# A change to a kernel

A Trainium2 kernel in raw Bass for eight cores. Each change is traced through the code before it is run; then its result is given, and at the end why.

## The inputs

From the reference program:

~~~python
kernel_name = 'mk_conv_preact_d2_conv_nchw96_61ad1a'
~~~

The reference program's inputs, by name, type and shape, before any split over the cores:

~~~text
x: float32 [2, 96, 96, 96]
L0_conv_W_in: float32 [96, 384]
L0_conv_b_in: float32 [384]
L0_conv_w_dw: float32 [192, 1, 3, 3]
L0_conv_b_dw: float32 [192]
L0_conv_A_log: float32 [768, 16]
L0_conv_Dp: float32 [768]
L0_conv_W_x: float32 [768, 38]
L0_conv_W_delta: float32 [6, 768]
L0_conv_b_delta: float32 [768]
L0_conv_ln_g: float32 [192]
L0_conv_ln_b: float32 [192]
L0_conv_W_out: float32 [192, 96]
L1_conv_xw: float32 [256, 96]
L1_conv_xb: float32 [256]
L1_conv_bcw: float32 [512, 96]
L1_conv_bcb: float32 [512]
L1_conv_dw: float32 [256, 96]
L1_conv_db: float32 [256]
L1_conv_yw: float32 [256, 256]
L1_conv_yb: float32 [256]
L1_conv_mw: float32 [256, 1024]
L1_conv_mb: float32 [256]
L1_conv_gw: float32 [256, 1024]
L1_conv_gb: float32 [256]
L1_conv_ow: float32 [96, 256]
L1_conv_ob: float32 [96]
~~~

## The kernel

This version passes the check below. Parts that the changes do not touch are left out, as marked.

~~~python
from contextlib import ExitStack
import concourse.bass as bass
from concourse import mybir
F32, F32R = mybir.dt.float32, mybir.dt.float32r
ALU = mybir.AluOpType
ACT = mybir.ActivationFunctionType
C, H, W = 96, 96, 96
L = H * W
D = 192
N = 16
EPS = 1e-5
BATCHES, CORES = 2, 8
QUARTERS = CORES // BATCHES
R4 = 4 * W
NR = L // R4
HH = H // 2
PW = W + 2
XR = 5
XB = (HH + 2) // XR
Z_EARLY = 3
SET_AT = {NR // 2 - 5: 0, NR // 2 - 2: 1}
T = 512
TB = T // 128
NCH = L // T
KT = 4 * D // 128
# ... lines 26 to 40 left out
SC_RING = 12
H_RING, DBU_RING = 3, 3
LAT = 256
NPASS = LAT // 128
NDIR = 4
DIRS = (0, 2, 1, 3)
SW = 2 * R4
NS = L // SW
HRING, CRING = 6, 2
LQ = L // QUARTERS
PIECES = 6
TM = LQ // PIECES
# ... lines 53 to 59 stand in the diff
    ctx = ExitStack()
    with ctx:
        def sb(name, shape):
            return ctx.enter_context(nc.sbuf_tensor(name, shape, F32))
        def sem(name):
            return ctx.enter_context(nc.semaphore(name))
# ... lines 66 to 72 left out
        mf_d = nc.dram_tensor("mf_d", [128, 8 * 2 * LAT], F32).ap()
        cst = sb("cst", [128, K_END])
# ... lines 75 to 79 left out
        one = cst[:, K_ONE:K_ONE + 1]
        picked = ctx.enter_context(nc.sbuf_tensor("picked", [128, 2 * NDIR * PIECES], mybir.dt.uint32))
        wz = sb("wz", [C, D])
        wzs = sb("wzs", [C, D])
        bzs = sb("bzs", [128, 2])
        taps = sb("taps", [128, 2, 9])
        vec = sb("vec", [128, 8])
        wx = sb("wx", [128, 2, 3, XC])
        wdl = sb("wdl", [97, KT * 128])
        aneg = sb("aneg", [128, N * KT])
        dps = sb("dps", [128, 2, 4])
        dsum = sb("dsum", [128, 2])
# ... lines 92 to 96 left out
        gn = sb("gn", [C, 8])
        b1t = sb("b1t", [128, 8])
        b1s = sb("b1s", [128, 8])
        nb1 = sb("nb1", [128, 2])
        zero = sb("zero", [128, 1])
        ybt = sb("ybt", [128, 2])
        bmt = sb("bmt", [128, 4])
# ... lines 104 to 109 stand in the diff
            out_ = []
            for n in sizes:
                out_.append(arena[:, at:at + n])
                at += n
            assert at <= ARENA, at
            return out_
        def part_at(name, at, shape):
            return nc.alloc_sbuf_tensor_at(name, shape, F32R, offset=arena_at + 4 * at).ap()
        (xr,) = lay(0, [L])
        xr = xr[0:C, :]
        p_xp, p_wa, p_wi, p_x2, p_ac, p_us, p_z = lay(L, [PW * PW, 9 * 128, D, 2 * (HH + 2) * PW, 2 * HH * W, 2 * R4, 4 * T])
        p_wa = p_wa[0:C + 1, :].rearrange("p (t d) -> p t d", t=9)
        p_xp = p_xp[0:C + 1, :].rearrange("p (h w) -> p h w", w=PW)
        p_wi = p_wi[0:C + 1, :]
        p_x2 = p_x2.rearrange("p (s h w) -> p s h w", s=2, w=PW)
# ... lines 125 to 137 stand in the diff
        taps_hi, taps_lo = (part_at(f"taps_{i}", at_taps + i * 9 * 128, [C + 1, 9, 128]) for i in range(2))
        assert at_taps + 2 * 9 * 128 <= ARENA
        (dt, du, dbu, h, bb, ab, uu, ee, ww, ll, xd, ys, sc) = lay(0, [
# ... lines 141 to 154 left out
        o_sq = o_sq.rearrange("p (q j t) -> p q j t", q=2, j=2)
        o_n = o_n.rearrange("p (q j t) -> p q j t", q=N_RING, j=2)
        o_g, o_z = (v.rearrange("p (q j t) -> p q j t", q=q, j=2) for v, q in ((o_g, G_RING), (o_z, LATE_RING)))
# ... lines 158 to 168 stand in the diff
        m_w = m_w.rearrange("p (k m) -> p k m", k=8)
        w_hi, w_lo = (part_at(f"w_{i}", at_first + (1 + i) * WEIGHTS, [128, 8, 2 * LAT]) for i in range(2))
        late = lay(0, [PIECE] * (PIECES + 2 * YRING - 4))
        *x_early, y_early = (v.rearrange("p (k t) -> p k t", k=NDIR) for v in early)
        late = [v.rearrange("p (k t) -> p k t", k=NDIR) for v in late]
# ... lines 174 to 183 left out
        c_hi, c_lo = (part_at(f"c_{i}", at_first + 2 * PIECE + i * LAT, [C, LAT]) for i in range(2))
        assert 2 * PIECE + 2 * LAT <= WEIGHTS
        bank = [ctx.enter_context(nc.psum_tensor(f"bank{i}", [128, T], F32)) for i in range(8)]
        P, DA, Y, MIX = bank[0:2], bank[2:4], bank[4:7], bank[7]
        WB = bank[6:8]
# ... lines 189 to 200 stand in the diff
        stats_mean = sem("stats_mean")
        group_psum = sem("group_psum")
        group_spread = sem("group_spread")
        group_deviation = sem("group_deviation")
        z_weights = sem("z_weights")
# ... lines 206 to 210 left out
        conv_weights_in = sem("conv_weights_in")
        conv_weights_ready = sem("conv_weights_ready")
        pads_zeroed = sem("pads_zeroed")
        edge_in = sem("edge_in")
        padded_ready = sem("padded_ready")
# ... lines 216 to 227 left out
        A_exped = sem("A_exped")
# ... lines 229 to 274 left out
        l1_psum = sem("l1_psum")
        l1_gate = sem("l1_gate")
        l1_bgate = sem("l1_bgate")
        l1_v = sem("l1_v")
# ... lines 279 to 306 left out
        def wait(eng, semaphore, count):
            if count > 0:
                eng.wait_ge(semaphore, count)
# ... lines 310 to 337 left out
        scans += [(1, d, s) for s in range(NS) for d in range(1, NDIR)]
        turn_of = {scan: n for n, scan in enumerate(scans)}
        first_half = turn_of[0, NDIR - 1, NS - 1] + 1
        copies = [scan for scan in scans if scan[1] >= 2]
        copy_of = {scan: n for n, scan in enumerate(copies)}
# ... lines 343 to 348 stand in the diff
            for turn in range(NCH + LAST_LAG):
                for lag, stage in stages:
                    if 0 <= turn - lag < NCH:
                        stage(turn - lag)
        LOADS = 18
# ... lines 354 to 373 stand in the diff
                    base = (2 * way + g) * D
                    loads.append((wx[:, g, 2 * way, :], wxp[base:base + 128, :]))
                    loads.append((wx[64 * way:64 * way + 64, g, 1, :], wxp[base + 128:base + D, :]))
# ... lines 377 to 386 stand in the diff
                sp.dma_start(z_d[0:128, at], p_z[:, c % 2, 0, :]).then_inc(z_stored[c % 2], 16)
                sp.dma_start(z_d[128:D, at], p_z[0:64, c % 2, 1, :]).then_inc(z_stored[c % 2], 16)
            def store_set(set_):
                if set_ == 0:
                    sp.wait_ge(sets_silu, 2)
                    for half in range(2):
                        sp.dma_start(u_d[128:D, half * HH * W:(half + 1) * HH * W],
                                     p_ac[64 * half:64 * half + 64, 0, :, :].rearrange("p h w -> p (h w)")) \
                            .then_inc(sets_stored, 16)
                else:
                    for half in range(2):
                        sp.wait_ge(sets_silu, 3 + half)
# ... lines 399 to 406 stand in the diff
                for q in range(2):
                    r = r2 * 2 + q
                    for c in z_with(r):
                        store_z(c)
                    sp.wait_ge(silu_done, r + 1)
# ... lines 412 to 418 stand in the diff
            for q in range(2):
                sp.wait_ge(z_stored[q], 32 * NCH // 2)
            barrier(sp, 0)
            def load_u(m):
# ... lines 423 to 425 left out
                for to, of in ((u[:, 0, :], u_d[0:128, fwd]), (u[0:64, 1, :], u_d[128:D, fwd]),
                               (u[:, 2, :], u_d[0:128, bwd]), (u[64:128, 3, :], u_d[128:D, bwd])):
                    sp.dma_start(to, of).then_inc(u_in[m % 2], 16)
# ... lines 429 to 431 left out
            def store_y(c):
# ... lines 433 to 436 left out
                sp.dma_start(yf_d[128:D, at], ys[0:64, 2, :]).then_inc(y_stored, 16)
                sp.dma_start(yb_d[128:D, at], ys[64:128, 2, :]).then_inc(y_stored, 16)
# ... lines 439 to 456 left out
            def load_sums(c):
                at, q = bass.ds(post[c] * T, T), in_slot(c)
                wait(sp, post_sum, 2 * (c - IN_RING + 1))
                if post[c] in (0, NCH - 1):
                    sp.wait_ge(y_stored, 64 * NCH)
                back = bass.ds(L - T - post[c] * T, T)
                for i, (of, where) in enumerate(((u_d, at), (yf_d, at), (yb_d, back))):
                    sp.dma_start(o_in[:, q, i, 0, :], of[0:128, where]).then_inc(post_in[q], 16)
                    sp.dma_start(o_in[0:64, q, i, 1, :], of[128:D, where]).then_inc(post_in[q], 16)
            sp.wait_ge(y_stored, 64 * (NCH - 1))
            sp.wait_ge(du_ready, KT * NCH)
            sp.wait_ge(xdbl_psum, NCH)
# ... lines 469 to 474 left out
            def load_late(c):
                at, late = bass.ds(post[c] * T, T), c % LATE_RING
                wait(sp, post_gated, 2 * (c - LATE_RING + 1))
                sp.dma_start(o_z[:, late, 0, :], z_d[0:128, at]).then_inc(post_z_in[late], 16)
                sp.dma_start(o_z[0:64, late, 1, :], z_d[128:D, at]).then_inc(post_z_in[late], 16)
                sp.dma_start(xr[:, at], x[0, :, at]).then_inc(post_z_in[late], 16)
# ... lines 481 to 493 stand in the diff
                sp.wait_ge(l1_stored[q], len(scans) // HRING * 16)
            barrier(sp, 3)
# ... lines 496 to 501 left out
        def _(pool):
            pool.memset(p_xp, 0.0).then_inc(pads_zeroed, 1)
            pool.wait_ge(taps_high, 1)
            pool.tensor_tensor(taps_lo, p_wa, taps_hi.bitcast(F32), ALU.subtract).then_inc(taps_split, 1)
# ... lines 506 to 511 left out
            def times_u(m, i):
                pool.wait_ge(dt_ready, KT * m + i + 1)
                wait(pool, dBu_ready, N * (m - 1))
                pool.tensor_tensor(du[:, m % 2, i, :], dt[:, m % 2, i, :], u_of(m, i), ALU.mult).then_inc(du_ready, 1)
# ... lines 516 to 555 left out
            def gather(to, rows, column, arrived):
                numbers = bass.IndirectOffsetOnAxis(ap=picked[0:to.shape[0], column:column + 1], axis=0)
                pool.indirect_dma_start(to, None, rows, numbers).then_inc(arrived, 16)
            def gather_states(ct, s):
                wait(pool, y_split, 2 * NDIR * (s - YRING + 1))
# ... lines 561 to 563 left out
            for q in range(HRING):
                pool.wait_ge(l1_stored[q], 16 * len(range(q, first_half, HRING)))
                wait(pool, x1_columns_stored[q % 2], 16 * (NR // 2))
# ... lines 567 to 574 left out
            for s in range(1, PIECES):
                gather_first_half(s)
                gather_states(1, s)
# ... lines 578 to 586 stand in the diff
            def group_std(i):
                act.wait_ge(group_psum, 2 * i + 2)
# ... lines 589 to 594 stand in the diff
                for j, n_ in halves:
                    act.activation(p_z[0:n_, c % 2, j, :], ZP[c % 2][j][0:n_, :], ACT.Silu, bias=bzs[0:n_, j:j + 1]) \
                        .then_inc(z_silu, 1)
            def silu_set(set_):
                for half in range(2):
# ... lines 600 to 620 stand in the diff
                    if r2 * 2 + q + 1 < NR // 2:
                        high_rows(r2 * 2 + q + 1)
                    for c in z_with(r2 * 2 + q):
                        silu_z(c)
                    wait(act, u_stored[q], 16 * r2)
                    act.wait_ge(conv_psum, r2 * 2 + q + 1)
                    act.activation(p_us[:, q, :], bank[q][:, 0:R4], ACT.Silu, bias=vec[:, 6:7]).then_inc(silu_done, 1)
# ... lines 628 to 630 left out
            def copy_xdbl(m):
# ... lines 632 to 634 left out
                act.copy(xd[0:XC, :], MIX[0:XC, :]).then_inc(xdbl_copied, 1)
            def reverse_rest(m):
                act.wait_ge(u_in[m % 2], 64 * (m // 2 + 1))
                act.copy(uu[64:128, m % 2, 1, :], uu[64:128, m % 2, 3, ::-1]).then_inc(u_reversed, 1)
            def copy_c(m):
# ... lines 640 to 642 left out
                act.copy(cct[:, m % 3, :, :], turned).then_inc(C_turned, 1)
# ... lines 644 to 713 left out
            def one_over_deviation(c):
                act.wait_ge(post_var, c + 1)
                wait(act, post_norm, 2 * (c - 1))
                act.activation(o_rs[:, c % 2, :], bank[2 + c % 2][:, :], ACT.Ln, bias=eps).then_inc(post_ln, 1)
                act.wait_ge(post_ln, c + 1)
                act.activation(o_rs[:, c % 2, :], o_rs[:, c % 2, :], ACT.Exp, scale=-0.5).then_inc(post_rstd, 1)
            def scale_norm(c):
                wait(act, post_out, c - N_RING + 1)
                for j, n_ in halves:
                    act.wait_ge(post_norm, 2 * c + j + 1)
                    act.activation(o_n[0:n_, c % N_RING, j, :], o_g[0:n_, c % G_RING, j, :], ACT.Identity,
                                   bias=vec[0:n_, 4 + j:5 + j], scale=vec[0:n_, 2 + j:3 + j]).then_inc(post_scaled, 1)
# ... lines 726 to 731 left out
            def gates(ct, r):
                i, at = ct * NR + r, slice(r * R4, (r + 1) * R4)
                psum = bank[i % 2 * 3]
                act.wait_ge(l1_psum, 3 * i + 1)
                act.activation(l_a[ct][:, at], psum[:, 0:R4], ACT.Sigmoid, bias=nb1[:, ct:ct + 1], scale=-1.0)
                wait(act, l1_bgate, i - 1)
                act.activation(l_sg[:, i % 2, :], psum[:, 0:R4], ACT.Sigmoid, bias=b1s[:, ct:ct + 1]).then_inc(l1_gate, 1)
            def copy_columns(ct, d, s):
                n = copy_of[ct, d, s]
                act.wait_ge(l1_v, (ct + 1) * NR)
                act.wait_ge(l1_gate, (ct + 1) * NR)
                if n >= CRING:
# ... lines 744 to 759 stand in the diff
            act.wait_ge(merge_weights_in, 16)
            for i in range(2 * NDIR):
                act.copy(w_hi[:, i, :], m_w[:, i, :]).then_inc(weight_high, 1)
            act.wait_ge(weight_split, 2 * NDIR)
            act.copy(c_hi, c_weights).then_inc(c_weight_high, 1)
            def high_x(m):
                act.wait_ge(merge_x1_in[m], 16 * NDIR)
                wait(act, merge_c_psum, 2 * NDIR * m)
                act.copy(x_hi, m_x[m]).then_inc(x1_high, 1)
            high_x(0)
            barrier(act, 3)
            def high_part(m):
                wait(act, merge_psum, 4 * (m - 1))
                for n, (ct, k) in enumerate(parts):
                    act.wait_ge(merge_y, 2 * NDIR * m + n + 1)
                    act.copy(y_hi[m % 2][:, n, :], m_y[ct][m % YRING][:, k, :]).then_inc(y_high, 1)
            high_part(0)
            for m in range(PIECES):
# ... lines 778 to 780 left out
                for j in range(2):
                    act.wait_ge(merge_psum, 4 * m + 2 * j + 1)
                    wait(act, merge_prod, 2 * (m - 1) + j + 1)
                    act.activation(m_g[:, j, :], bank[2 * j][:, 0:TM], ACT.Sigmoid, bias=bmf[:, 2 + j:3 + j]) \
                        .then_inc(merge_gate, 1)
# ... lines 786 to 802 stand in the diff
                dve.bn_aggr(mv[:, :], bnst[:, :]).then_inc(stats_mean, 1)
                dve.wait_ge(group_psum, 2 * i + 1)
                dve.tensor_copy(gn[:, 0:1], WB[0][0:C, 0:1])
                dve.drain()
                dve.tensor_tensor(gn[:, 1:2], mv[:, 0:1], gn[:, 0:1], ALU.subtract)
                dve.drain()
# ... lines 809 to 811 left out
                dve.reciprocal(gn[:, 3:4], gn[:, 5:6])
                dve.drain()
                dve.scalar_tensor_tensor(gn[:, 4:5], gn[:, 0:1], -1.0, gn[:, 3:4], ALU.mult, ALU.mult)
                dve.drain()
# ... lines 816 to 841 stand in the diff
                    for half in range(2):
                        r0, n_ = half * HH // 2, HH // 2
                        rows = p_ac[:, set_, r0:r0 + n_, :]
                        moved = p_x2[:, set_, r0 + tap // 3:r0 + tap // 3 + n_, tap % 3:tap % 3 + W]
                        if tap == 0:
                            dve.tensor_scalar(rows, moved, taps[:, set_, 0:1], None, ALU.mult).then_inc(tap_added, 1)
                        else:
# ... lines 849 to 854 stand in the diff
            dve.memset(carry[:, :, :], 0.0).then_inc(carry_zeroed, 1)
            dve.wait_ge(carry_zeroed, 1)
# ... lines 857 to 864 left out
            def scan(g, k):
# ... lines 866 to 871 left out
                dve.tensor_tensor_scan(h[:, g % H_RING, k, :], DA[k % 2][:, :], dbu[:, g % DBU_RING, k, :], carry[:, n, k:k + 1],
                                       ALU.mult, ALU.add).then_inc(scanned, 1)
# ... lines 874 to 916 left out
            def inputs(ct, r):
# ... lines 918 to 925 left out
                dve.scalar_tensor_tensor(l_v[ct][:, at], x_psum[:, 0:R4], b1s[:, 2 + ct:3 + ct],
                                         l_t[:, i % 2, :], ALU.add, ALU.mult).then_inc(l1_v, 1)
            def scan(ct, d, s):
                n, at = turn_of[ct, d, s], slice(s * SW, (s + 1) * SW)
                before = turn_of[ct, d, s - 1] if s else None
                wait(dve, l1_stored[n % HRING], 16 * (n // HRING))
                wait(dve, l1_scanned, max(n - 1, before + 1 if s else 0))
                start = l_h[:, before % HRING, SW - 1:SW] if s else zero[:, :]
                if d < 2:
                    dve.wait_ge(l1_v, ct * NR + 2 * (s + 1) if d == 0 else (ct + 1) * NR)
# ... lines 936 to 940 left out
                dve.tensor_tensor_scan(l_h[:, n % HRING, :], a, v, start, ALU.mult, ALU.add).then_inc(l1_scanned, 1)
# ... lines 942 to 946 left out
            dve.wait_ge(x1_columns_copied, NR)
# ... lines 948 to 952 left out
                scan(1, 0, s)
                scan(0, 3, s)
# ... lines 955 to 960 stand in the diff
                    .then_inc(weight_split, 1)
            dve.wait_ge(c_weight_high, 1)
            dve.tensor_tensor(c_lo, c_weights, c_hi.bitcast(F32), ALU.subtract).then_inc(c_weight_split, 1)
            def low_x(m):
                dve.wait_ge(x1_high, m + 1)
                wait(dve, merge_c_psum, 2 * NDIR * m)
# ... lines 967 to 969 left out
            def low_part(m, n):
                ct, k = parts[n]
                dve.wait_ge(y_high, 2 * NDIR * m + n + 1)
                dve.tensor_tensor(y_lo[m % 2][:, n, :], m_y[ct][m % YRING][:, k, :], y_hi[m % 2][:, n, :].bitcast(F32),
                                  ALU.subtract).then_inc(y_split, 1)
            def times_c(m):
                for n, (ct, k) in enumerate(parts):
                    y, use = m_y[ct][m % YRING][:, k, :], 2 * NDIR * m + n
                    dve.wait_ge(merge_in[ct][m], 16 * NDIR)
                    dve.wait_ge(merge_c_psum, use + 1)
                    dve.scalar_tensor_tensor(y, bank[5 + use % 3][:, 0:TM], b1s[:, 6 + ct:7 + ct], y,
                                             ALU.add, ALU.mult).then_inc(merge_y, 1)
# ... lines 982 to 985 left out
            def close(m):
                dve.wait_ge(merge_out_psum, m + 1)
                x_ = m_x[m][:, 0, :]
                dve.scalar_tensor_tensor(x_, bank[4][0:C, 0:TM], obt[:, 0:1], x_, ALU.add, ALU.add).then_inc(merge_out, 1)
            times_c(0)
            for m in range(PIECES):
# ... lines 992 to 996 left out
                for j in range(2):
                    dve.wait_ge(merge_gate, 2 * m + j + 1)
                    dve.wait_ge(merge_psum, 4 * m + 2 * j + 2)
                    dve.scalar_tensor_tensor(m_p[:, j, :], bank[2 * j + 1][:, 0:TM], bmf[:, j:j + 1], m_g[:, j, :],
                                             ALU.add, ALU.mult).then_inc(merge_prod, 1)
            close(PIECES - 1)
# ... lines 1003 to 1028 stand in the diff
            pe.matmul(WB[1][0:64, 1:2], wz[:, 128:D], gn[:, 4:5], start=True, stop=True).then_inc(z_bias_psum, 1)
            def project_z(c):
                pe.wait_ge(z_bias, 1)
                wait(pe, z_silu, 2 * (c - 1))
# ... lines 1033 to 1044 stand in the diff
                if i < XB:
                    for half in range(2):
                        at = half * HH + row
                        mm = pe.matmul(bank[2 + i % 2][64 * half:64 * half + 64, 0:XR * PW], p_wi[:, 128:D],
                                       p_xp[:, at:at + XR, :].rearrange("p h w -> p (h w)"), start=True, stop=True)
                else:
# ... lines 1051 to 1058 stand in the diff
                    for c in z_with(r):
                        project_z(c)
                    wait(pe, silu_done, r - 1)
                    pe.wait_ge(rows_split, r + 1)
                    for tap in range(9):
                        hi, lo = taps_hi[:, tap, :], taps_lo[:, tap, :]
                        xh, xl = (v[q][:, tap // 3:tap // 3 + 4, tap % 3:tap % 3 + W] for v in (x_rows_hi, x_rows_lo))
                        for i, (w, x_) in enumerate(((hi, xh), (hi, xl), (lo, xh))):
                            mm = pe.matmul(bank[q][:, 0:R4], w, x_, start=(tap + i == 0), stop=(tap == 8 and i == 2))
                    mm.then_inc(conv_psum, 1)
            barrier(pe, 0)
            def xdbl(m):
# ... lines 1071 to 1075 left out
                pe.matmul(o, wx[:, 0, 2, :], u[:, 2, ::-1], start=False, stop=True).then_inc(xdbl_psum, 1)
            def turn_c(m):
                pe.wait_ge(xdbl_copied, m + 1)
                for b in range(TB):
                    mm = pe.transpose(MIX[:, b * C:(b + 1) * C], xd[0:C, b * 128:(b + 1) * 128], cst[0:C, K_ID:K_ID + C])
                mm.then_inc(C_turned_psum, 1)
# ... lines 1082 to 1092 left out
            def turn_h(g, b):
# ... lines 1094 to 1096 left out
                for k in range(KT):
                    to = P[b % 2][:, k // 2 * 128:(k // 2 + 1) * 128]
                    mm = turn(to, h[:, g % H_RING, k, at], k == 0)
                mm.then_inc(h_turned, 1)
            def add_block(g, b):
# ... lines 1102 to 1104 left out
                for pair in range(PAIRS):
                    if n == 0 and b == 0:
                        wait(pe, y_copied, PAIRS * (c - 1) + pair + 1 if c else 0)
                    mm = turn(Y[pair][:, b * 128:(b + 1) * 128], sc[:, use % SC_RING, pair * 128:(pair + 1) * 128],
# ... lines 1109 to 1135 left out
            def mean(c):
                pe.wait_ge(post_sum, 2 * (c + 1))
                wait(pe, post_centred, 2 * (c - 1))
                over_channels(bank[c % 2][:, :], ones, o_g[:, c % G_RING]).then_inc(post_mean, 1)
            def variance(c):
                pe.wait_ge(post_square, 2 * (c + 1))
                wait(pe, post_ln, c - 1)
                over_channels(bank[2 + c % 2][:, :], ones, o_sq[:, c % 2]).then_inc(post_var, 1)
            def project_out(c):
                pe.wait_ge(post_gated, 2 * (c + 1))
                wait(pe, x1_ready, c - 1)
                over_channels(bank[4 + c % 2][0:C, :], w_out, o_n[:, c % N_RING]).then_inc(post_out, 1)
            turns([(MEAN, mean), (VAR, variance), (OUT, project_out)])
            barrier(pe, 2)
            group_norm(1)
            pe.wait_ge(l1_weights_scaled, 1)
            def gate_bias():
# ... lines 1153 to 1163 stand in the diff
                        w = 2 * part + ct
                        pe.matmul(bank[i % 2 * 3 + j][:, 0:R4], l_w[:, w * 128:(w + 1) * 128],
                                  xr[:, r * R4:(r + 1) * R4], start=True, stop=True).then_inc(l1_psum, 1)
            barrier(pe, 3)
            pe.wait_ge(weight_split, 2 * NDIR)
            pe.wait_ge(c_weight_split, 1)
            def project_c(m, first, last):
                pe.wait_ge(x1_split, m + 1)
                for n in range(first, last):
# ... lines 1173 to 1177 left out
                    for i, (w, x_) in enumerate(((hi, xh), (hi, xl), (lo, xh))):
                        mm = pe.matmul(bank[5 + use % 3][:, 0:TM], w, x_, start=(i == 0), stop=(i == 2))
                    mm.then_inc(merge_c_psum, 1)
            def mix(m, j):
                wait(pe, merge_prod if j % 2 else merge_gate, 2 * (m - 1) + j // 2 + 1)
                col = (LAT if j % 2 == 0 else 0) + (j // 2) * 128
                for n, (ct, k) in enumerate(parts):
                    hi, lo = (w[:, 2 * k + ct, col:col + 128] for w in (w_hi, w_lo))
                    yh, yl = y_hi[m % 2][:, n, :], y_lo[m % 2][:, n, :]
                    if j == 0:
                        pe.wait_ge(y_split, 2 * NDIR * m + n + 1)
                    for i, (w, y) in enumerate(((hi, yh), (hi, yl), (lo, yh))):
                        mm = pe.matmul(bank[j][:, 0:TM], w, y, start=(n + i == 0), stop=(n == 2 * NDIR - 1 and i == 2))
                mm.then_inc(merge_psum, 1)
            def project(m):
                pe.wait_ge(merge_prod, 2 * m + 2)
                wait(pe, merge_out, m)
                for j in range(2):
                    mm = pe.matmul(bank[4][0:C, 0:TM], owt[:, j, :], m_p[:, j, :], start=(j == 0), stop=(j == 1))
                mm.then_inc(merge_out_psum, 1)
# ... lines 1198 to 1208 left out
def kernel(**inputs):
# ... lines 1210 to 1222 left out
    wx = v["L0_conv_W_x"]
# ... lines 1224 to 1227 left out
    const = np.zeros((128, K_END), f)
# ... lines 1229 to 1236 left out
    inner = np.zeros((PW, PW), f)
# ... lines 1238 to 1244 left out
    wdw = v["L0_conv_w_dw"].reshape(D, 9)
# ... lines 1246 to 1249 left out
        "v192": np.concatenate([tiles(a, 2) for a in (bz, v["L0_conv_ln_g"], v["L0_conv_ln_b"])] + [bdw], 1),
# ... lines 1251 to 1258 left out
        "yb": tiles(v["L1_conv_yb"], 2),
# ... lines 1260 to 1285 left out
~~~

## The check

Each version is built for the chip and then run in the instruction-level simulator with its race detector on. The run must end, and the outputs must be finite and agree with the reference within bounds. A version can fail by a data race, a semaphore race, a deadlock, NaN or inf, wrong values, a read of memory that it has not written, or a refusal by the build. The simulator fills memory that was never written with NaN and refuses most reads of bytes that still belong to an earlier tile.

## Change 1, to the kernel above

~~~diff
--- before.py
+++ after.py
@@ -53,7 +53,9 @@
 YRING = 3
 K_ID, K_REV, K_GM, K_MEAN, K_EPS, K_ONE = 0, 128, 256, 256 + C, 384 + C, 385 + C
 K_END = K_ONE + 1
-ARENA = 48000
+ARENA = 48896
+IMAGE_PIECES = 6
+FOLD_AT = 5
 ENGINES = 5
 def vmamba_then_s6(nc, x, win, wdw, wdv, v192, wxp, alog, dp, wdel, wout, w1, b1, yw, yb, wt, bm, ow, ob, const, inner,
                    pick, out):
@@ -104,6 +106,7 @@
         bmf = sb("bmf", [128, 4])
         owt = sb("owt", [128, 2, C])
         obt = sb("obt", [C, 1])
+        l_yw = sb("l_yw", [128, 2, LAT])
         arena = sb("arena", [128, ARENA])
         arena_at = nc.sbuf_base - 4 * ARENA
         def lay(at, sizes):
@@ -125,13 +128,8 @@
         p_ac = p_ac.rearrange("p (s h w) -> p s h w", s=2, w=W)
         p_us = p_us.rearrange("p (q t) -> p q t", q=2)
         p_z = p_z.rearrange("p (q j t) -> p q j t", q=2, j=2)
-        p_wt, p_yw = lay(L + PW * PW + 9 * 128 + D, [8 * 512, 2 * LAT])
-        (p_mf,) = lay(ARENA - 8 * 512, [8 * 512])
-        p_wb = p_us.rearrange("p q t -> p (q t)")[:, 0:512]
-        p_wt, p_mf = (v.rearrange("p (k m) -> p k m", k=8) for v in (p_wt, p_mf))
-        p_yw = p_yw.rearrange("p (k m) -> p k m", k=2)
         step = 6 * PW + 4
-        at_rows = ARENA - 8 * 512 - 1904
+        at_rows = 42000
         at_taps = at_rows + 4 * step
         x_rows_hi = [part_at(f"x_rows_hi_{q}", at_rows + q * step, [C + 1, 6, PW]) for q in range(2)]
         x_rows_lo = [part_at(f"x_rows_lo_{q}", at_rows + (2 + q) * step, [C + 1, 6, PW]) for q in range(2)]
@@ -158,11 +156,13 @@
         second, l_0 = lay(0, [2 * L, 2 * L])
         l_av = [v.rearrange("p (i l) -> p i l", i=2) for v in (l_0, second)]
         l_a, l_v = (l_av[0][:, 0, :], l_av[1][:, 1, :]), (l_av[0][:, 1, :], l_av[1][:, 0, :])
-        l_w, l_sg, l_t, l_h, l_cp, l_x = lay(4 * L, [8 * 128, 2 * R4, 2 * R4, HRING * SW, CRING * 2 * SW, 2 * R4])
+        l_w, l_sg, l_t, l_h, l_cp, l_x, l_wt = lay(
+            4 * L, [8 * 128, 2 * R4, 2 * R4, HRING * SW, CRING * 2 * SW, 2 * R4, 2 * 2 * LAT])
         l_sg, l_t, l_x = (v.rearrange("p (q t) -> p q t", q=2) for v in (l_sg, l_t, l_x))
         l_h = l_h.rearrange("p (q t) -> p q t", q=HRING)
         l_cp = l_cp.rearrange("p (q i t) -> p q i t", q=CRING, i=2)
         l_w, l_x = l_w[0:C, :], l_x[0:C]
+        l_wt = l_wt.rearrange("p (k m) -> p k m", k=2)
         PIECE, WEIGHTS = NDIR * TM, 8 * 2 * LAT
         at_first, at_tail = 2 * L, 4 * L + 8 * 128
         m_w, _, _, *early = lay(at_first, [WEIGHTS] * 3 + [PIECE] * 4)
@@ -189,12 +189,12 @@
         ZP = (bank[4:6], bank[6:8])
         phase_done = sem("phase_done")
         weights_in = sem("weights_in")
-        merge_parts_in = [sem(f"merge_parts_in_{half}") for half in range(2)]
+        yw_in = sem("yw_in")
+        merge_part_in = sem("merge_part_in")
         norm_weights_in = sem("norm_weights_in")
-        image_in = [sem(f"image_in_{half}") for half in range(2)]
+        image_in = [sem(f"image_in_{i}") for i in range(IMAGE_PIECES)]
         merge_weight_psum = sem("merge_weight_psum")
         merge_weight_copied = sem("merge_weight_copied")
-        merge_bias_step = sem("merge_bias_step")
         merge_bias_psum = sem("merge_bias_psum")
         merge_bias = sem("merge_bias")
         merge_weight_stored = sem("merge_weight_stored")
@@ -343,6 +343,10 @@
         parts = [(ct, k) for ct in range(NPASS) for k in range(NDIR)]
         halves = ((0, 128), (1, 64))
         post = [*range(1, NCH - 1), 0, NCH - 1]
+        def fold_round(d):
+            return 1 + FOLD_AT * d
+        def fold_turn(d):
+            return NS + 4 * (fold_round(d) // 2) + 9
         def in_slot(c):
             return IN_RING - 1 - c % IN_RING
         def turns(stages):
@@ -354,20 +358,15 @@
         block = ctx.enter_context(nc.Block())
         @block.sync
         def _(sp):
-            sp.dma_start(ybt[:, :], yb).then_inc(merge_parts_in[0], 16)
-            sp.dma_start(p_yw, yw.rearrange("(k p) m -> p k m", p=128)).then_inc(merge_parts_in[0], 16)
-            for half, arrived in enumerate(merge_parts_in):
-                part = wt[half * 2 * LAT:(half + 1) * 2 * LAT, :]
-                sp.dma_start(p_wt[:, 4 * half:4 * half + 4, :], part.rearrange("(k p) m -> p k m", p=128)).then_inc(arrived, 16)
-            for half, arrived in enumerate(image_in):
-                at = bass.ds(half * L // 2, L // 2)
+            for i, arrived in enumerate(image_in):
+                at = bass.ds(i * L // IMAGE_PIECES, L // IMAGE_PIECES)
                 sp.dma_start(xr[:, at], x[0, :, at]).then_inc(arrived, 16)
-            for to, of in ((cst[:, :], const), (aneg[:, :], alog), (vec[:, :], v192), (wz[:, :], win[0:C, D:2 * D])):
-                sp.dma_start(to, of).then_inc(norm_weights_in, 16)
+            sp.wait_ge(pads_zeroed, 1)
+            sp.dma_start(p_xp[C:C + 1, :, :], inner.rearrange("o (h w) -> o h w", w=PW)).then_inc(edge_in, 16)
             loads = [
                 (dps[:, :, :], dp), (wdl[:, :], wdel), (wo[0:128, 0, :], wout[0:128, :]), (wo[0:64, 1, :], wout[128:D, :]),
                 (b1t[:, :], b1), (bmt[:, :], bm), (owt[:, :, :], ow.rearrange("(k p) c -> p k c", p=128)),
-                (obt[:, :], ob), (taps[:, :, :], wdv), (picked[:, :], pick),
+                (obt[:, :], ob), (ybt[:, :], yb), (picked[:, :], pick),
             ]
             for g in range(2):
                 for way in range(2):
@@ -377,10 +376,6 @@
             assert len(loads) == LOADS
             for to, of in loads:
                 sp.dma_start(to, of).then_inc(weights_in, 16)
-            sp.dma_start(p_wa, wdw[:, 0:128].unsqueeze(0).broadcast_to([C + 1, 9, 128])).then_inc(conv_weights_in, 16)
-            sp.dma_start(p_wi, win[:, 0:D]).then_inc(conv_weights_in, 16)
-            sp.wait_ge(pads_zeroed, 1)
-            sp.dma_start(p_xp[C:C + 1, :, :], inner.rearrange("o (h w) -> o h w", w=PW)).then_inc(edge_in, 16)
             def store_z(c):
                 at = bass.ds(c * T, T)
                 sp.wait_ge(z_silu, 2 * (c + 1))
@@ -399,8 +394,6 @@
                         rows = slice(half * HH // 2, (half + 1) * HH // 2)
                         sp.dma_start(u_d[0:128, (HH + half * HH // 2) * W:(HH + (half + 1) * HH // 2) * W],
                                      p_ac[:, 1, rows, :].rearrange("p h w -> p (h w)")).then_inc(sets_stored, 16)
-            sp.wait_ge(merge_weight_copied, 8)
-            sp.dma_start(mf_d, p_mf.rearrange("p k m -> p (k m)")).then_inc(merge_weight_stored, 16)
             for c in range(Z_EARLY):
                 store_z(c)
             for r2 in range(NR // 4):
@@ -412,7 +405,6 @@
                     sp.dma_start(u_d[0:128, bass.ds(r * R4, R4)], p_us[:, q, :]).then_inc(u_stored[q], 16)
                     if r in SET_AT:
                         store_set(SET_AT[r])
-            sp.wait_ge(merge_weight_stored, 16)
             sp.wait_ge(sets_stored, 64)
             for q in range(2):
                 sp.wait_ge(u_stored[q], 16 * NR // 4)
@@ -481,13 +473,29 @@
             turns([(ADD, load_later_sums), (LATE, load_late)])
             sp.dma_start(l_w, w1).then_inc(l1_weights_in, 16)
             barrier(sp, 2)
+            def load_merge_part(d):
+                part = wt[d * LAT:(d + 1) * LAT, :].rearrange("(k p) m -> p k m", p=128)
+                wait(sp, merge_weight_stored, 16 * d)
+                sp.dma_start(l_wt, part).then_inc(merge_part_in, 16)
+            def store_merge_part(d):
+                sp.wait_ge(merge_weight_copied, 2 * (d + 1))
+                sp.dma_start(mf_d[:, 2 * d * 2 * LAT:(2 * d + 2) * 2 * LAT], l_wt.rearrange("p k m -> p (k m)")) \
+                    .then_inc(merge_weight_stored, 16)
             sp.dma_start(x1_d[0], xr).then_inc(x1_stored, 16)
+            sp.dma_start(l_yw[:, :, :], yw.rearrange("(k p) m -> p k m", p=128)).then_inc(yw_in, 16)
+            load_merge_part(0)
             for n, (ct, d, s) in enumerate(scans):
+                for part in range(NDIR):
+                    if n == fold_turn(part):
+                        store_merge_part(part)
+                    if n == fold_turn(part) + 2 and part + 1 < NDIR:
+                        load_merge_part(part + 1)
                 for r in range(2 * n, 2 * n + 2) if n < NS else ():
                     sp.wait_ge(x1_columns_copied, r + 1)
                     sp.dma_start(x1_d[1, :, r * R4:(r + 1) * R4], l_x[:, r % 2, :]).then_inc(x1_columns_stored[r % 2], 16)
                 sp.wait_ge(l1_scanned, n + 1)
                 if n + 1 == first_half:
+                    sp.wait_ge(merge_weight_stored, 16 * NDIR)
                     sp.dma_start(m_w.rearrange("p k m -> p (k m)"), mf_d).then_inc(merge_weights_in, 16)
                 sp.dma_start(h_d[ct][DIRS[d], :, s * SW:(s + 1) * SW], l_h[:, n % HRING, :]).then_inc(l1_stored[n % HRING], 16)
             for q in range(HRING):
@@ -578,9 +586,11 @@
             barrier(pool, 4)
         @block.scalar
         def _(act):
-            for i in range(8):
-                act.wait_ge(merge_weight_psum, i + 1)
-                act.copy(p_mf[:, i, :], bank[i % 4][:, :]).then_inc(merge_weight_copied, 1)
+            for to, of in ((cst[:, :], const), (vec[:, :], v192), (wz[:, :], win[0:C, D:2 * D]), (aneg[:, :], alog)):
+                act.dma_start(to, of).then_inc(norm_weights_in, 16)
+            act.dma_start(p_wi, win[:, 0:D]).then_inc(conv_weights_in, 16)
+            act.dma_start(taps[:, :, :], wdv).then_inc(conv_weights_in, 16)
+            act.dma_start(p_wa, wdw[:, 0:128].unsqueeze(0).broadcast_to([C + 1, 9, 128])).then_inc(conv_weights_in, 16)
             act.wait_ge(norm_weights_in, 64)
             act.activation(aneg[:, :], aneg[:, :], ACT.Exp).then_inc(A_exped, 1)
             act.preload_act_table(ACT.Sqrt)
@@ -589,6 +599,12 @@
                 act.activation(gn[:, 5:6], WB[0][0:C, 1:2], ACT.Sqrt, bias=eps[0:C, :]).then_inc(group_deviation, 1)
             group_std(0)
             act.preload_act_table(ACT.Silu)
+            act.wait_ge(z_weights, 1)
+            act.wait_ge(pads_zeroed, 1)
+            for i in range(IMAGE_PIECES // 2, IMAGE_PIECES):
+                act.wait_ge(image_in[i], 16)
+            act.activation(p_xp[0:C, HH + 1:H + 1, 1:W + 1], xr[:, HH * W:L].rearrange("c (h w) -> c h w", w=W), ACT.Identity,
+                           scale=gn[:, 3:4], bias=gn[:, 4:5]).then_inc(padded_ready, 1)
             def silu_z(c):
                 act.wait_ge(z_psum, c + 1)
                 wait(act, z_stored[c % 2], 32 * (c // 2))
@@ -600,21 +616,23 @@
                     act.wait_ge(tap_added, set_ * 18 + 17 + half)
                     rows = p_ac[:, set_, half * HH // 2:(half + 1) * HH // 2, :]
                     act.activation(rows, rows, ACT.Silu, bias=vec[:, 7 - set_:8 - set_]).then_inc(sets_silu, 1)
-            for c in range(Z_EARLY):
-                silu_z(c)
             def high_rows(r):
                 wait(act, conv_psum, r - 1)
                 act.copy(x_rows_hi[r % 2], conv_rows(r)).then_inc(rows_high, 1)
-            act.wait_ge(merge_bias_psum, 1)
-            for i in range(2 * XB):
+            def copy_projection(i):
                 act.wait_ge(projection_psum, i + 1)
                 act.copy(p_x2[:, i // XB, i % XB * XR:(i % XB + 1) * XR, :],
                          bank[2 + i % 2][:, 0:XR * PW].rearrange("p (h w) -> p h w", w=PW)).then_inc(projection_copied, 1)
+            for i in range(XB):
+                copy_projection(i)
+            for c in range(Z_EARLY):
+                silu_z(c)
             act.wait_ge(conv_weights_ready, 1)
-            act.wait_ge(merge_weight_stored, 16)
             act.copy(taps_hi, p_wa).then_inc(taps_high, 1)
+            for i in range(XB, 2 * XB):
+                copy_projection(i)
             act.wait_ge(edge_in, 16)
-            act.wait_ge(padded_ready, 1)
+            act.wait_ge(padded_ready, 2)
             high_rows(0)
             for r2 in range(NR // 4):
                 for q in range(2):
@@ -744,16 +762,24 @@
                     act.wait_ge(l1_scanned, turn_of[copies[n - CRING]] + 1)
                 act.copy(l_cp[:, n % CRING, :, :].rearrange("p i (w h) -> p i w h", h=H),
                          columns(l_av[ct], s, SW // H, d == 3)).then_inc(l1_columns_copied, 1)
+            def copy_merge_part(r):
+                for d in range(NDIR):
+                    if r == fold_round(d):
+                        for ct in range(NPASS):
+                            act.wait_ge(merge_weight_psum, d + 1)
+                            act.copy(l_wt[:, ct, :], bank[6 + ct][:, :]).then_inc(merge_weight_copied, 1)
             for r in range(NR):
                 gates(0, r)
             gates(1, 0)
             gates(1, 1)
+            copy_merge_part(1)
             for s in range(NS):
                 copy_columns(0, 2, s)
                 copy_columns(0, 3, s)
                 for r in range(2 * s + 2, 2 * s + 4):
                     if r < NR:
                         gates(1, r)
+                        copy_merge_part(r)
             for s in range(NS):
                 for d in (2, 3):
                     copy_columns(1, d, s)
@@ -786,17 +812,9 @@
             barrier(act, 4)
         @block.vector
         def _(dve):
-            dve.wait_ge(merge_parts_in[0], 48)
-            dve.tensor_scalar(p_wb, p_wt[:, 0, :], ybt[:, 0:1], None, ALU.mult).then_inc(merge_bias_step, 1)
-            for k in range(1, 8):
-                dve.wait_ge(merge_bias_step, k)
-                if k == 4:
-                    dve.wait_ge(merge_parts_in[1], 16)
-                dve.scalar_tensor_tensor(p_wb, p_wt[:, k, :], ybt[:, k % 2:k % 2 + 1], p_wb, ALU.mult, ALU.add) \
-                    .then_inc(merge_bias_step, 1)
-            for half in range(2):
-                dve.wait_ge(image_in[half], 16)
-                for c in range(half * NCH // 2, (half + 1) * NCH // 2):
+            for i in range(IMAGE_PIECES):
+                dve.wait_ge(image_in[i], 16)
+                for c in range(i * NCH // IMAGE_PIECES, (i + 1) * NCH // IMAGE_PIECES):
                     dve.bn_stats(bnst[:, 6 * c:6 * c + 6], xr[:, c * T:(c + 1) * T])
             def group_norm(i):
                 dve.drain()
@@ -816,26 +834,16 @@
             dve.wait_ge(norm_weights_in, 64)
             group_norm(0)
             dve.tensor_scalar(wzs[:, :], wz[:, :], gn[:, 3:4], None, ALU.mult).then_inc(z_weights, 1)
+            dve.wait_ge(pads_zeroed, 1)
+            dve.tensor_scalar(p_xp[0:C, 1:HH + 1, 1:W + 1], xr[:, 0:HH * W].rearrange("c (h w) -> c h w", w=W), gn[:, 3:4],
+                              gn[:, 4:5], ALU.mult, ALU.add).then_inc(padded_ready, 1)
             dve.wait_ge(z_bias_psum, 1)
             dve.tensor_tensor(bzs[:, 0:1], WB[1][:, 0:1], vec[:, 0:1], ALU.add)
             dve.tensor_tensor(bzs[0:64, 1:2], WB[1][0:64, 1:2], vec[0:64, 1:2], ALU.add)
             dve.drain().then_inc(z_bias, 1)
-            dve.wait_ge(conv_weights_in, 32)
+            dve.wait_ge(conv_weights_in, 48)
             dve.tensor_tensor(p_wa, p_wa, p_wi[:, 0:128].unsqueeze(1).broadcast_to([C + 1, 9, 128]), ALU.mult) \
                 .then_inc(conv_weights_ready, 1)
-            dve.wait_ge(pads_zeroed, 1)
-            dve.tensor_scalar(p_xp[0:C, 1:H + 1, 1:W + 1], xr.rearrange("c (h w) -> c h w", w=W), gn[:, 3:4],
-                              gn[:, 4:5], ALU.mult, ALU.add).then_inc(padded_ready, 1)
-            dve.wait_ge(weights_in, 16 * LOADS)
-            dve.tensor_tensor(wx[:, 0, :, :], wx[:, 0, :, :], wx[:, 1, :, :], ALU.add)
-            dve.tensor_scalar(wdl[:, :], wdl[:, :], 0.5, None, ALU.mult)
-            dve.tensor_tensor(dps[:, :, 0:2], dps[:, :, 0:2], dps[:, :, 2:4], ALU.add)
-            dve.drain()
-            dve.tensor_tensor(dsum[:, :], dps[:, :, 0], dps[:, :, 1], ALU.add)
-            dve.wait_ge(merge_bias_psum, 1)
-            dve.tensor_tensor(bmf[:, :], bank[0][:, 0:4], bmt[:, :], ALU.add).then_inc(merge_bias, 1)
-            dve.wait_ge(A_exped, 1)
-            dve.tensor_scalar(aneg[:, :], aneg[:, :], -1.0, None, ALU.mult)
             for set_ in range(2):
                 dve.wait_ge(projection_copied, XB * (set_ + 1))
                 for tap in range(9):
@@ -849,6 +857,15 @@
                             dve.wait_ge(tap_added, set_ * 18 + (tap - 1) * 2 + half + 1)
                             dve.scalar_tensor_tensor(rows, moved, taps[:, set_, tap:tap + 1], rows, ALU.mult, ALU.add) \
                                 .then_inc(tap_added, 1)
+                if set_ == 0:
+                    dve.wait_ge(weights_in, 16 * LOADS)
+                    dve.tensor_tensor(wx[:, 0, :, :], wx[:, 0, :, :], wx[:, 1, :, :], ALU.add)
+                    dve.tensor_scalar(wdl[:, :], wdl[:, :], 0.5, None, ALU.mult)
+                    dve.tensor_tensor(dps[:, :, 0:2], dps[:, :, 0:2], dps[:, :, 2:4], ALU.add)
+                    dve.drain()
+                    dve.tensor_tensor(dsum[:, :], dps[:, :, 0], dps[:, :, 1], ALU.add)
+                    dve.wait_ge(A_exped, 1)
+                    dve.tensor_scalar(aneg[:, :], aneg[:, :], -1.0, None, ALU.mult)
             barrier(dve, 0)
             dve.memset(xd[64:96, :], 0.0)
             dve.memset(xd[96:97, :], 1.0)
@@ -955,6 +972,12 @@
             for s in range(NS):
                 for d in range(1, NDIR):
                     scan(1, d, s)
+            dve.wait_ge(merge_bias_psum, NDIR)
+            dve.wait_ge(l1_psum, 3 * NPASS * NR)
+            for d in range(NDIR):
+                wait(dve, merge_bias, d)
+                dve.tensor_tensor(bmf[:, :], bank[fold_round(d) % 2 * 3 + 2][:, R4 + 4 * d:R4 + 4 * d + 4], bmf[:, :] if d else bmt[:, :], ALU.add) \
+                    .then_inc(merge_bias, 1)
             for i in range(2 * NDIR):
                 dve.wait_ge(weight_high, i + 1)
                 dve.tensor_tensor(w_lo[:, i, :], m_w[:, i, :], w_hi[:, i, :].bitcast(F32), ALU.subtract) \
@@ -1003,26 +1026,12 @@
             barrier(dve, 4)
         @block.tensor
         def _(pe):
-            for d in range(NDIR):
-                if d % 2 == 0:
-                    pe.wait_ge(merge_parts_in[d // 2], 16 if d else 48)
-                for ct in range(NPASS):
-                    wait(pe, merge_weight_copied, 2 * d + ct - 3)
-                    for j in range(2):
-                        mm = pe.matmul(bank[(2 * d + ct) % 4][:, :], p_yw[:, j, ct * 128:ct * 128 + 128], p_wt[:, 2 * d + j, :],
-                                       start=(j == 0), stop=(j == 1))
-                    mm.then_inc(merge_weight_psum, 1)
             def group_norm(i):
                 pe.wait_ge(stats_mean, i + 1)
                 pe.matmul(WB[0][0:C, 0:1], gmask, mv[:, 0:1], start=True, stop=True).then_inc(group_psum, 1)
                 pe.wait_ge(group_spread, i + 1)
                 pe.matmul(WB[0][0:C, 1:2], gmask, gn[:, 2:3], start=True, stop=True).then_inc(group_psum, 1)
             pe.wait_ge(norm_weights_in, 64)
-            pe.wait_ge(merge_bias_step, 8)
-            pe.wait_ge(merge_weight_copied, 8)
-            for i in range(4):
-                mm = pe.matmul(bank[0][:, i:i + 1], p_wb[:, i * 128:(i + 1) * 128], one, start=True, stop=True)
-            mm.then_inc(merge_bias_psum, 1)
             group_norm(0)
             pe.wait_ge(z_weights, 1)
             pe.matmul(WB[1][:, 0:1], wz[:, 0:128], gn[:, 4:5], start=True, stop=True)
@@ -1033,12 +1042,7 @@
                 at = slice(c * T, (c + 1) * T)
                 pe.matmul(ZP[c % 2][0][:, :], wzs[:, 0:128], xr[:, at], start=True, stop=True)
                 pe.matmul(ZP[c % 2][1][0:64, :], wzs[:, 128:D], xr[:, at], start=True, stop=True).then_inc(z_psum, 1)
-            for c in range(Z_EARLY):
-                project_z(c)
-            pe.wait_ge(conv_weights_ready, 1)
-            pe.wait_ge(edge_in, 16)
-            pe.wait_ge(padded_ready, 1)
-            for i in range(2 * XB):
+            def project(i):
                 if i >= 2:
                     pe.wait_ge(projection_copied, i - 1)
                 row = i % XB * XR
@@ -1051,8 +1055,16 @@
                     mm = pe.matmul(bank[2 + i % 2][:, 0:XR * PW], p_wi[:, 0:128],
                                    p_xp[:, HH + row:HH + row + XR, :].rearrange("p h w -> p (h w)"), start=True, stop=True)
                 mm.then_inc(projection_psum, 1)
+            pe.wait_ge(conv_weights_in, 48)
+            pe.wait_ge(edge_in, 16)
+            pe.wait_ge(padded_ready, 2)
+            for i in range(XB):
+                project(i)
+            for c in range(Z_EARLY):
+                project_z(c)
+            for i in range(XB, 2 * XB):
+                project(i)
             pe.wait_ge(taps_split, 1)
-            pe.wait_ge(merge_bias, 1)
             for r2 in range(NR // 4):
                 for q in range(2):
                     r = r2 * 2 + q
@@ -1153,11 +1165,29 @@
                 for j in range(8):
                     mm = pe.matmul(WB[1][:, j:j + 1], l_w[:, j * 128:(j + 1) * 128], gn[:, 0:1], start=True, stop=True)
                 mm.then_inc(l1_bias_psum, 1)
+            def fold_merge_part(d):
+                pe.wait_ge(yw_in, 16)
+                pe.wait_ge(merge_part_in, 16 * (d + 1))
+                wait(pe, merge_weight_copied, 2 * d)
+                pe.wait_ge(l1_v, NR + fold_round(d) - 1)
+                for i in range(4):
+                    for j in range(2):
+                        mm = pe.matmul(bank[fold_round(d) % 2 * 3 + 2][:, R4 + 4 * d + i:R4 + 4 * d + i + 1], l_wt[:, j, i * 128:(i + 1) * 128],
+                                       ybt[:, j:j + 1], start=(j == 0), stop=(j == 1))
+                mm.then_inc(merge_bias_psum, 1)
+                for ct in range(NPASS):
+                    for j in range(2):
+                        mm = pe.matmul(bank[6 + ct][:, :], l_yw[:, j, ct * 128:ct * 128 + 128], l_wt[:, j, :],
+                                       start=(j == 0), stop=(j == 1))
+                mm.then_inc(merge_weight_psum, 1)
             for ct in range(NPASS):
                 for r in range(NR):
                     i = ct * NR + r
                     if i == 2:
                         gate_bias()
+                    for d in range(NDIR):
+                        if ct == 1 and r == fold_round(d):
+                            fold_merge_part(d)
                     wait(pe, l1_gate, i - 1)
                     wait(pe, l1_v, i - 1)
                     for j, part in enumerate((0, 2, 1)):
~~~

### Trace

1. Inventory of the diff, in order.
 - Constants: `ARENA` 48000→48896; new `IMAGE_PIECES = 6`, `FOLD_AT = 5`.
 - New SBUF tensor `l_yw` [128,2,256]. Arena tiles `p_wt`, `p_yw`, `p_mf`, `p_wb` go; `at_rows` becomes 42000; `l_wt` (1024 floats) joins the L1 layout.
 - Semaphores: `yw_in`, `merge_part_in`, six `image_in`; `merge_bias_step` goes.
 - New helpers `fold_round`, `fold_turn`.
 - SP: image in six pieces, `edge_in` earlier, norm and conv loads gone; the merge weights load and store inside the scan loop.
 - ACT: issues the norm/conv DMAs, writes half of `p_xp`, orders projections differently, adds `copy_merge_part`.
 - DVE: stats per piece, half of `p_xp`, moved preparation, `bmf` summed late from banks 5 and 2.
 - PE: the early fold goes; `project` is reordered; `fold_merge_part` is added in the L1 rounds, banks 2/5 (columns 384+) and 6/7.

2. Arena space. L1 layout: 4·9216 + 1024 + 768 + 768 + 4608 + 3072 + 768 + 1024 = 48896, equal to `ARENA`. The p layout ends at 9216 + 9604 + 1152 + 192 + 9800 + 9216 + 768 + 2048 = 41996, below 42000. Taps start at 42000 + 4·592 = 44368 and end at 46672. The arena takes 195584 of about 212992 usable bytes. The printed small tensors plus 2048 for `l_yw` come to very roughly 11 KB, but lines 92 to 96 and `XC` are unseen, so no exact total can be formed. Nothing printed shows an overflow.

3. Image pieces: L/6 = 1536 = three 512-chunks, and 18/6 = 3 chunks per wait, so stats match. ACT writes rows from HH·W = 4608, pieces 3 to 5, and waits on those. DVE has waited on all six. Both wait `pads_zeroed`. Readers wait `padded_ready` 2, the total, so no partial count lets them through.

4. Moved loads. `weights_in` has 10 + 8 = 18 loads, matching `LOADS`. `taps` is now under `conv_weights_in`, awaited at 48 by DVE before its tap loop. `ybt` counts in `weights_in`, awaited by DVE before barrier 0, long before PE's fold. `norm_weights_in` is 4·16 = 64, as waited.

5. Early order. PE does projections 0..XB-1, three z chunks, then XB..2XB-1; ACT copies in the same order. ACT's taps copy between them waits `conv_weights_ready`, which DVE gives without needing the later projections. The removed wait for `merge_weight_stored` guarded `p_mf`, which no longer exists. No cycle here.

6. PSUM for the fold. NR = 24 and `fold_round` = 1, 6, 11, 16, so the bias banks are 5, 2, 5, 2, columns 384 to 399. Round matmuls write columns 0:384. Does `start=True` damage earlier sums? The Trainium skill's PSUM page says it clears bits over the bank, not data; each column's pair is issued back to back and nothing adds to it later, so the values survive. PE waits `l1_v` ≥ 24 + r − 1, so round i−2, the last of the same parity, has been read out. Banks 6/7 are reused only after `merge_weight_copied` 2d.

7. Late bias. DVE waits `merge_bias_psum` 4 and `l1_psum` 3·2·24 = 144, all PE work of the phase, before reading banks 5 and 2. PE's next writes to them follow `weight_split`, which DVE increments later. The sum `bmt` + four parts equals the former eight-step sum.

8. `l_wt` reuse. ACT overwrites it after `merge_weight_psum` d+1. SP stores it after copied 2(d+1), and the next load waits stored 16·(d+1). `mf_d` columns d·1024 to (d+1)·1024 match k = 2d + ct. These orders are sound, but they tie PE to SP's position in the scan loop, so progress needs tracing.

9. Turn numbers. NS = 12. `fold_turn` = 21, 33, 41, 53, and loads of parts 1, 2, 3 stand at the top of n = 23, 35, 43. Reaching n = 35 requires iteration 34 to pass `sp.wait_ge(l1_scanned, n + 1)`, that is 35. Which scan is turn 34? The list's first part and lines 948 to 952 are left out. The printed lines show `scan(1, 0, s)`, `scan(0, 3, s)` closing an s loop, 36 scans in the last group, and ACT pairing the (0,2,s) and (0,3,s) copies. `fold_turn` itself counts NS + 4 per s. So the order is taken as 12 turns, then four per s with (1,0,s) third.

10. Load of part 1 at n = 23. Scan 22 = 12 + 4·2 + 2 is (1,0,2). By `dve.wait_ge(l1_v, ct * NR + 2 * (s + 1) ...)` it needs `l1_v` 24 + 6 = 30, rounds r = 0..5. PE stops for part 1 at r = 6. Scan 22 therefore runs, SP gets to 23, and the load goes out. Part 0 was loaded before the loop, and ACT's copy for r = 1 needs no scan beyond the first pass.

11. Load of part 2 at n = 35. Scan 34 = 12 + 4·5 + 2 is (1,0,5), which needs `l1_v` 24 + 12 = 36, so round i = 35, r = 11, must be through `inputs`. PE at ct = 1, r = 11 calls `fold_merge_part(2)` before that round's matmuls, and it waits `merge_part_in` 48. Only `load_merge_part(2)` at n = 35 supplies the third 16.

12. Does anything break this ring? SP's check sits at the head of iteration 35, after the wait of iteration 34. DVE's ring gives room ahead but cannot skip `l1_v`. PE is in program order for matmuls and stops on its wait. So SP waits on scan 34, scan 34 waits on round 35, round 35 waits on PE's fold, and the fold waits on SP.

13. Part 3 for completeness: load at 43, after scan 42 = (1,0,7), which needs 24 + 16 = 40, r ≤ 15; the fold is at r = 16. That would be fine. Only the 6→11 step fails: r//2 advances by two there (3 to 5), and by three in the other steps.

14. Weighing. The arena layouts, PSUM and semaphore counts close on the printed lines. The cycle of steps 11 and 12 does not depend on timing, given the four-per-s order, and that order is the only inferred piece. The forecast is a deadlock in the L1 scan phase.

Verdict before the run: it deadlocks (chance of passing: 14 in 100).

### Result

The version deadlocked.

~~~text
DeadlockException: Deadlock detected!
simulate(): machine quiescent with 9 timeline(s) still parked — deadlock:
  Core 0: DVE waits for ACT, ACT waits for PE, PE waits for SP, SP waits for DVE.
  Core 0: DVE is stuck at I-21676 (EventSemaphore, just before kernel.py:939): l1_gate (Sem200) is 35 and must be >= 36. ACT I-14237 (Activation, kernel.py:756) would add 1, but comes 1 instruction after I-14235, where ACT is stuck; 12 more instructions would add to it.
  Core 0: ACT is stuck at I-14235 (Activation, kernel.py:754): l1_psum (Sem199) is 105 and must be >= 106. PE I-38290 (Matmult, kernel.py:1195) would add 1, but comes 14 instructions after I-38275, where PE is stuck; 38 more instructions would add to it.
  Core 0: PE is stuck at I-38275 (EventSemaphore, just before kernel.py:1175): merge_part_in (Sem103) is 32 and must be >= 48. SP I-1175 (DMACopy, kernel.py:479) would add 16, but comes 2 instructions after I-1171, where SP is stuck; 1 more instruction would add to it.
  Core 0: SP is stuck at I-1171 (DMACopy, kernel.py:500): l1_scanned (Sem203) is 33 and must be >= 34. DVE I-21684 (TensorScalarPtr, kernel.py:958) would add 1, but comes 5 instructions after I-21676, where DVE is stuck; 62 more instructions would add to it.
  Core 0: PL is stuck at I-3464 (EventSemaphore, just after kernel.py:560
~~~

## Trying a fix

Steps 11 and 12 found this ring: PE waits `merge_part_in` 48 (at 32) in front of round 35, ACT's `l1_psum` stops at 105, DVE's `l1_gate` at 35. One detail differs: SP stops a turn earlier, at `l1_scanned` 34 in iteration 33. The third load must stand at n = 33 or before.

~~~diff
--- before.py
+++ after.py
@@ -347,5 +347,5 @@
             return 1 + FOLD_AT * d
         def fold_turn(d):
-            return NS + 4 * (fold_round(d) // 2) + 9
+            return NS + 4 * (fold_round(d) // 2) + 5
         def in_slot(c):
             return IN_RING - 1 - c % IN_RING
~~~

Stores now stand at n = 17, 29, 37, 49 and loads at 19, 31, 39. The third load needs only `l1_scanned` 31, while 33 was reached without it. The risk is a store too early: it waits for ACT's copy, which likely needs only scans already allowed by the six `l_h` slots. The semaphore counts and the buffers stay the same, and the last store precedes `first_half`. The late `bmf` sum, never reached so far, could hide a second fault. Chance of passing: 83 in 100.

The patched version passed the check.

The run confirms that the deadlock is gone and that the late `bmf` sum, reached now, gives right values; the patched version was not run on a chip. The patch cures the fault and adds no wait. It gives up four turns between a fold and its store, where SP may now wait for ACT. That `first_half` lies beyond n = 49 rests on the left-out start of `scans`; the pass bears it out, since SP waits there for all four stores. No printed assertion checks that each load's turn comes early enough for its round.

## Why change 1 failed

The rule, from the code, is that the load of part d+1 must come at a turn whose preceding scans need, and stand behind in DVE's program order, only rounds before `fold_round(d+1)`, since PE holds that round back until the load arrives. Before the change SP issued the loads of all merge parts at its start, behind no scan, and PE folded before its first round.

A chip would hang too: these are real semaphore waits, and the Trainium skill's page on hangs names unsatisfiable waits as a cause.

The trace in hindsight. Steps 11 and 12 decided it: part 2's load sits behind a scan that needs the round PE holds back. Step 12's link "SP waits on scan 34" is false: its "wait of iteration 34" was never reached. DVE was already stopped in program order, at the gate of round 35 ahead of turn 33's scan, and not by the `l1_v` wait of (1,0,5). Step 12's ring also left out ACT, which cannot compute that gate before PE's matmuls of the round. Step 9 inferred the order of turns from the printed lines around those left out; the message fits four per group but does not print the order. The pass of the patched version settles the space sum left open in step 2, for the build.

To carry over. When a load that one engine's in-order stream waits for is hung on another stream's turn number, compute for every part which rounds the scans before that turn need or stand behind in their engine's program order, and check that all of them precede the round that waits; integer division can make a single part fail.
